# A change to a kernel

A Trainium2 kernel in Tile for eight cores. Each change is traced through the code before it is run; then its result is given, and at the end why.

## The inputs

From the reference program:

~~~python
kernel_name = 'mk_xattn_ffn_d2_seqx_r2_599342'
~~~

The reference program's inputs, by name, type and shape, before any split over the cores:

~~~text
x: bfloat16 [8, 100, 512]
ctx_1024: bfloat16 [8, 722, 512]
L0_xattn_w_q: bfloat16 [512, 512]
L0_xattn_w_k: bfloat16 [512, 512]
L0_xattn_w_v: bfloat16 [512, 512]
L0_xattn_w_o: bfloat16 [512, 512]
L0_ffn_gate_w: bfloat16 [8, 512]
L0_ffn_balance_bias: bfloat16 [8]
L0_ffn_w1: bfloat16 [8, 1024, 512]
L0_ffn_w2: bfloat16 [8, 512, 1024]
L1_xattn_Wq: bfloat16 [512, 512]
L1_xattn_bq: bfloat16 [512]
L1_xattn_Wk: bfloat16 [512, 512]
L1_xattn_bk: bfloat16 [512]
L1_xattn_Wv: bfloat16 [512, 512]
L1_xattn_bv: bfloat16 [512]
L1_xattn_Wo: bfloat16 [512, 512]
L1_xattn_bo: bfloat16 [512]
L1_ffn_Wg: bfloat16 [8, 512]
L1_ffn_ln_scale: bfloat16 [8, 512]
L1_ffn_ln_bias: bfloat16 [8, 512]
L1_ffn_W1: bfloat16 [8, 512, 128]
L1_ffn_b1: bfloat16 [8, 128]
L1_ffn_W2: bfloat16 [8, 128, 512]
L1_ffn_b2: bfloat16 [8, 512]
~~~

## The kernel

This version passes the check below.

~~~python
from concourse import mybir, bass
from concourse.masks import make_identity
BF = mybir.dt.bfloat16
F32 = mybir.dt.float32
U32 = mybir.dt.uint32
AF = mybir.ActivationFunctionType
OP = mybir.AluOpType
AX = mybir.AxisListType
ET = mybir.EngineType
CORES = ("core_a", "core_b", "hbm")
T = 100
D = 512
NK = 722
NKP = 768
KL = NK - 640
HK = 361
NH = 16
E = 8
GROUPS = [list(range(8))]
SCALE = 1.0 / (32.0 ** 0.5)
SHIFT = 32.0
SUM_LO, SUM_HI = 1e-28, 1e34
def input_shard_spec():
    return {
        "x": (CORES, None, None),
        "ctx_1024": (CORES, None, None),
        "L0_ffn_w1": (CORES, None, None),
        "L0_ffn_w2": (CORES, None, None),
    }
def kernel(tc, ins, outs):
    nc = tc.nc
    with tc.sbuf_pool(name="sb", bufs=1) as sb, \
         tc.sbuf_pool(name="rot", bufs=2) as rot, \
         tc.psum_pool(name="ps", bufs=1) as ps, \
         tc.manual_schedule(engines={ET.PE, ET.Activation, ET.DVE, ET.Pool}):
        body(tc, nc, ins, outs, sb, rot, ps)
def body(tc, nc, ins, outs, sb, rot, ps):
    def one(shape=(128, 512), dt=F32):
        return ps.tile(list(shape), dt, name="one", tag="one", bufs=3)
    def two():
        return ps.tile([128, 2, 512], F32, name="two", tag="two", bufs=2)
    def acc_bank():
        return ps.tile([128, 512], F32, name="acc", tag="acc", bufs=1)
    turn_no = [0]
    def flat():
        turn_no[0] += 1
        return two()[:, 0, :] if turn_no[0] % 5 in (2, 4) else one()[:]
    def load_t(src, rows, name, eng=nc.sync):
        t = sb.tile([128, src.shape[-1] // 128, rows], BF, name=name)
        eng.dma_start_transpose(out=t[:], in_=src)
        return t
    ctx = ins["ctx_1024"]
    CA = 368
    ctxT = sb.tile([128, 4, NKP], BF, name="ctxT")
    nc.sync.dma_start_transpose(out=ctxT[:, :, 0:CA], in_=ctx[0, 0:CA, :])
    wk, wq = ins["L0_xattn_w_k"], ins["L0_xattn_w_q"]
    wk0 = [load_t(wk[0:256, :], 256, "wk00")]
    xb = sb.tile([T, D], BF, name="xb")
    nc.scalar.dma_start(out=xb[:], in_=ins["x"][0])
    ct2 = sb.tile([2, D], BF, name="ct2")
    nc.scalar.dma_start(out=ct2[:], in_=ctx[0, 720:722, :])
    nc.sync.dma_start_transpose(out=ctxT[:, :, CA:720], in_=ctx[0, CA:720, :])
    wq0 = [load_t(wq[0:256, :], 256, "wq00")]
    wk0.append(load_t(wk[256:512, :], 256, "wk01"))
    wq0.append(load_t(wq[256:512, :], 256, "wq01"))
    wv0 = load_t(ins["L0_xattn_w_v"][:, :], 512, "wv0")
    wo0 = load_t(ins["L0_xattn_w_o"][:, :], 512, "wo0")
    wv1 = load_t(ins["L1_xattn_Wv"][:, :], 512, "wv1")
    w1T = load_t(ins["L0_ffn_w1"][0], 1024, "w1T")
    w2T = load_t(ins["L0_ffn_w2"][0], 512, "w2T")
    wk1 = load_t(ins["L1_xattn_Wk"][:, :], 512, "wk1")
    wq1 = load_t(ins["L1_xattn_Wq"][:, :], 512, "wq1")
    wo1 = load_t(ins["L1_xattn_Wo"][:, :], 512, "wo1")
    W1f = sb.tile([128, E, 4, 128], BF, name="W1f")
    W2f = sb.tile([128, E, D], BF, name="W2f")
    nc.scalar.preload_act_table_set("natural_log_exp_and_others")
    ident = sb.tile([128, 128], BF, name="ident")
    make_identity(nc, ident[:])
    ones = sb.tile([128, 512], BF, name="ones")
    nc.vector.memset(ones[:], 1.0)
    nc.vector.memset(ctxT[:, :, NK:NKP], 0.0)
    pts = [sb.tile([128, 12, 128], BF, name=f"pt{i}") for i in range(6)]
    for t in pts:
        nc.vector.memset(t[:, :, T:128], 0.0)
    small = sb.tile([32, D], BF, name="small")
    for i, nm in enumerate(("L0_ffn_gate_w", "L1_ffn_Wg", "L1_ffn_ln_scale", "L1_ffn_ln_bias")):
        nc.gpsimd.dma_start(out=small[8 * i:8 * i + 8, :], in_=ins[nm][:, :])
    small2 = sb.tile([20, 128], BF, name="small2")
    for i, nm in enumerate(("L1_xattn_bq", "L1_xattn_bk", "L1_xattn_bv")):
        nc.gpsimd.dma_start(out=small2[4 * i:4 * i + 4, :], in_=ins[nm][:].rearrange("(a b) -> a b", b=128))
    nc.gpsimd.dma_start(out=small2[12:20, :], in_=ins["L1_ffn_b1"][:, :])
    k0, k1 = [sb.tile([128, 4, NKP], BF, name=n) for n in ("k0", "k1")]
    v0, v1 = [sb.tile([128, 6, NH, 33], BF, name=n) for n in ("v0", "v1")]
    oTs = [sb.tile([128, 4, 128], BF, name=f"oT{i}") for i in range(2)]
    for o in oTs:
        nc.gpsimd.memset(o[:, :, T:128], 0.0)
    for k in (k0, k1):
        nc.gpsimd.memset(k[:, :, NK:NKP], 0.0)
    for v in (v0, v1):
        nc.gpsimd.memset(v[:, :, :, 32:33], 1.0)
    bo_all = sb.tile([T, D], BF, name="bo_all")
    nc.gpsimd.dma_start(out=bo_all[:], in_=ins["L1_xattn_bo"][:].rearrange("(a b) -> a b", a=1).to_broadcast([T, D]))
    b2 = sb.tile([8, D], BF, name="b2")
    nc.gpsimd.dma_start(out=b2[:], in_=ins["L1_ffn_b2"][:, :])
    bal = sb.tile([1, E], BF, name="bal")
    nc.gpsimd.dma_start(out=bal[:], in_=ins["L0_ffn_balance_bias"][:].rearrange("(a b) -> a b", a=1))
    iota8 = sb.tile([T, E], F32, name="iota8")
    nc.gpsimd.iota(iota8[:], pattern=[[1, E]], base=0, channel_multiplier=0, allow_small_or_imprecise_dtypes=True)
    def warm(n, p=None):
        if p is None:
            p = one()
        for i in range(n):
            nc.tensor.matmul(p[:], lhsT=ones[:, 0:128], rhs=ones[:], start=True, stop=True)
    def ln_stats(stats, mv=None, rstd=None):
        if mv is None:
            mv = rot.tile([T, 2], F32, name="bnmv")
            rstd = rot.tile([T, 1], F32, name="rstd")
        nc.vector.bn_aggr(mv[:], stats[:].rearrange("p a b -> p (a b)"))
        lv = rot.tile([T, 1], F32, name="bnlv")
        nc.scalar.activation(lv[:], mv[:, 1:2], AF.Ln, bias=1e-5)
        nc.scalar.activation(rstd[:], lv[:], AF.Exp, scale=-0.5)
        return mv, rstd
    def ln_apply(src, mv, rstd, xh, parts=2):
        n = D // parts
        for c in range(parts):
            cols = slice(n * c, n * c + n)
            nc.vector.tensor_scalar(xh[:, cols], src[:, cols], mv[:, 0:1], rstd[:], op0=OP.subtract, op1=OP.mult)
    def transpose_half(xh, xT, c, pairs=False, p=None):
        p = one([128, 2, T], BF) if p is None else p
        for k in range(2):
            cols = bass.ds(256 * c + k, 128, step=2) if pairs else slice((2 * c + k) * 128, (2 * c + k + 1) * 128)
            nc.tensor.transpose(p[:, k, :], xh[:, cols], ident[0:T, 0:T])
        nc.vector.tensor_copy(xT[:, 2 * c:2 * c + 2, :], p[:])
    def transpose_x(xh, xT):
        for c in range(2):
            transpose_half(xh, xT, c)
    def q_piece(q, xT, w, wo, o, n, bias):
        p = one([128, n, T])
        for i in range(n):
            for k in range(4):
                nc.tensor.matmul(p[:, i, :], lhsT=w[:, k, wo + 128 * i:wo + 128 * i + 128], rhs=xT[:, k, :],
                                 start=(k == 0), stop=(k == 3))
        if bias is None:
            nc.vector.tensor_copy(q[:, o:o + n, :], p[:])
        else:
            nc.vector.tensor_tensor(q[:, o:o + n, :], p[:], bias[:, o:o + n].unsqueeze(2).to_broadcast([128, n, T]),
                                    op=OP.add)
    def k_mm(c, w, wo, p=None, ks=range(4)):
        if p is None:
            p = one()
        for k in ks:
            nc.tensor.matmul(p[:, 0:HK], lhsT=w[:, k, wo:wo + 128], rhs=ctxT[:, k, HK * c:HK * c + HK],
                             start=(k == 0), stop=(k == 3))
        return p
    def k_ev(kT, o, c, p, bias, eng):
        dst = kT[:, o, HK * c:HK * c + HK]
        if bias is None and eng == "act":
            nc.scalar.copy(dst, p[:, 0:HK])
        elif bias is None:
            nc.vector.tensor_copy(dst, p[:, 0:HK])
        elif eng == "act":
            nc.scalar.activation(dst, p[:, 0:HK], AF.Identity, bias=bias[:, o:o + 1])
        else:
            nc.vector.tensor_scalar(dst, p[:, 0:HK], bias[:, o:o + 1], None, op0=OP.add)
    def k_piece(kT, o, w, wo, bias, eng):
        for c in range(2):
            k_ev(kT, o, c, k_mm(c, w, wo), bias, eng)
    def v_mm(i, w, p=None, ks=range(4)):
        if p is None:
            p = one()
        for k in ks:
            nc.tensor.matmul(p[:], lhsT=ctxT[:, k, 128 * i:128 * i + 128], rhs=w[:, k, :], start=(k == 0),
                             stop=(k == 3))
        return p
    def v_ev(v, i, p, eng):
        dst = v[:, i, :, 0:32]
        src = p[:].rearrange("p (h d) -> p h d", d=32)
        if eng == "act":
            nc.scalar.copy(dst, src)
        else:
            nc.vector.tensor_copy(dst, src)
    class Attn:
        def __init__(self, l, qT, kT, v, w, resid, vbias):
            self.l, self.qT, self.kT, self.v, self.w = l, qT, kT, v, w
            self.resid, self.vbias = resid, vbias
            self.oT = oTs[int(l)]
            self.at = sb.tile([T, NH, 32], BF, name="at" + l)
            self.rec = sb.tile([T, NH], F32, name="rec" + l)
            self.mv = sb.tile([T, 2], F32, name="mv" + l)
            self.rstd = sb.tile([T, 1], F32, name="rstd" + l)
            self.xo = sb.tile([T, D], F32, name="xo" + l)
            self.xh = sb.tile([T, D], BF, name="xh" + l)
            self.xT = sb.tile([128, 4, T], BF, name="xT" + l)
        def scores(self, p, split=()):
            g, jj = p // 2, 2 * (p % 2)
            pt = pts[p % 6]
            banks, tiles = {}, {}
            for j in range(2):
                if j in split:
                    banks[j] = [one(), one()]
                else:
                    tiles[j] = two()
                    banks[j] = [tiles[j][:, c, :] for c in range(2)]
            for i in range(6):
                for j in range(2):
                    rows = slice(32 * (jj + j), 32 * (jj + j) + 32)
                    c, s = divmod(i, 3)
                    nc.tensor.matmul(banks[j][c][:, s * T:(s + 1) * T], lhsT=self.kT[rows, g, 128 * i:128 * i + 128],
                                     rhs=self.qT[rows, g, :], start=True, stop=True)
            for j in range(2):
                if j in split:
                    for c in range(2):
                        nc.scalar.activation(pt[:, 6 * j + 3 * c:6 * j + 3 * c + 3, 0:T],
                                             banks[j][c][:, 0:3 * T].rearrange("p (s t) -> p s t", s=3), AF.Exp,
                                             bias=-SHIFT, scale=SCALE)
                else:
                    nc.scalar.activation(pt[:, 6 * j:6 * j + 6, 0:T].rearrange("p (c s) t -> p c s t", c=2),
                                         tiles[j][:, :, 0:3 * T].rearrange("p c (s t) -> p c s t", s=3), AF.Exp,
                                         bias=-SHIFT, scale=SCALE)
        SEG = ((0, 8), (8, 12), (12, 16))
        def values(self, p):
            if p == 6:
                self.acc = one([128, 4, 33])
            elif p in (0, 4):
                self.acc = ps.tile([128, 8, 33], F32, name="acc", tag="acc", bufs=1)
            base = {0: 0, 1: 0, 2: 8, 3: 12}[p // 2] if p >= 4 else 0
            for j in range(2):
                h = 2 * p + j
                for i in range(6):
                    r = KL if i == 5 else 128
                    nc.tensor.matmul(self.acc[:, h - base, :], lhsT=pts[p % 6][0:r, 6 * j + i, :],
                                     rhs=self.v[0:r, i, h, :], start=(i == 0), stop=(i == 5))
        def normalize(self, seg):
            a, b = self.SEG[seg]
            o = self.acc
            nc.vector.reciprocal(self.rec[:, a:b], o[0:T, 0:b - a, 32])
            nc.vector.tensor_tensor(self.at[:, a:b, :], o[0:T, 0:b - a, 0:32],
                                    self.rec[:, a:b].unsqueeze(2).to_broadcast([T, b - a, 32]), op=OP.mult)
        def turn(self, g, n):
            p = one([128, n, T], BF)
            flat = self.at[:].rearrange("t h d -> t (h d)")
            for i in range(n):
                nc.tensor.transpose(p[:, i, :], flat[:, (g + i) * 128:(g + i + 1) * 128], ident[0:T, 0:T])
            dst = self.oT[:, g:g + n, 0:T]
            if self.vbias is None:
                nc.vector.tensor_copy(dst, p[:])
            else:
                nc.vector.tensor_tensor(dst, p[:], self.vbias[:, g:g + n].unsqueeze(2).to_broadcast([128, n, T]),
                                        op=OP.add)
        def count(self):
            self.cb = rot.tile([T, 2, NH], BF, name="cntb")
            nc.gpsimd.tensor_scalar(self.cb[:, 0, :], self.rec[:], 1.0 / SUM_HI, None, op0=OP.is_lt)
            nc.gpsimd.tensor_scalar(self.cb[:, 1, :], self.rec[:], 1.0 / SUM_LO, None, op0=OP.is_gt)
        def flag(self):
            p = one()
            nc.tensor.matmul(p[0:1, 0:2 * NH], lhsT=ones[0:T, 0:1], rhs=self.cb[:].rearrange("t a h -> t (a h)"),
                             start=True, stop=True)
            self.fp = p
        def flag_reduce(self):
            fl = sb.tile([1, 1], mybir.dt.int32, name="flag" + self.l)
            nc.vector.tensor_reduce(out=fl[:], in_=self.fp[0:1, 0:2 * NH], axis=AX.X, op=OP.max)
            return fl
        def o_start(self):
            self.ph = [two(), two()]
            for half in range(2):
                for n, r in enumerate(self.resid):
                    nc.tensor.matmul(self.ph[half][:, 0, 0:256], lhsT=ident[0:T, :],
                                     rhs=r[:, 256 * half:256 * half + 256], start=(n == 0), stop=False)
        def o_part(self, g, half):
            cols = slice(256 * half, 256 * half + 256)
            nc.tensor.matmul(self.ph[half][:, 0, 0:256], lhsT=self.oT[:, g, :], rhs=self.w[:, g, cols],
                             start=False, stop=(g == 3))
        def o_parts(self, gs):
            for g in gs:
                for half in range(2):
                    self.o_part(g, half)
        def o_second(self, gs, copy=nc.scalar.copy):
            self.stats = rot.tile([T, 2, 6], F32, name="bnst")
            for half in range(2):
                for g in gs:
                    self.o_part(g, half)
                p = self.ph[half][0:T, 0, 0:256]
                nc.vector.bn_stats(self.stats[:, half, :], p)
                copy(self.xo[:, 256 * half:256 * half + 256], p)
        def norm_a(self):
            ln_stats(self.stats, self.mv, self.rstd)
        def norm_b(self):
            ln_apply(self.xo[:], self.mv, self.rstd, self.xh)
        def norm_c(self):
            transpose_x(self.xh, self.xT)
        def true_max(self):
            flat = self.at[:].rearrange("t h d -> t (h d)")
            with tc.For_i(0, 4) as g:
                gs = bass.ds(g, 1)
                qg = rot.tile([128, T], BF, name="qg_fb", bufs=1)
                kg = rot.tile([128, NK], BF, name="kg_fb", bufs=1)
                vg = rot.tile([128, 6, 4, 33], BF, name="vg_fb", bufs=1)
                ag = rot.tile([T, 128], BF, name="ag_fb", bufs=1)
                nc.gpsimd.tensor_copy(qg[:], self.qT[:, gs, :].rearrange("p a t -> p (a t)"))
                nc.gpsimd.tensor_copy(kg[:], self.kT[:, gs, 0:NK].rearrange("p a t -> p (a t)"))
                nc.gpsimd.tensor_copy(vg[:], self.v[:, :, bass.ds(4 * g, 4), :])
                for j in range(4):
                    rows = slice(32 * j, 32 * j + 32)
                    p = two()
                    for c in range(2):
                        nc.tensor.matmul(p[0:T, c, 0:HK], lhsT=qg[rows, :], rhs=kg[rows, HK * c:HK * c + HK],
                                         start=True, stop=True)
                    nm = rot.tile([T, 1], F32, name="nm_fb")
                    nc.vector.tensor_reduce(out=nm[:], in_=p[0:T, :, 0:HK], axis=AX.XY, op=OP.max, negate=True)
                    nc.gpsimd.tensor_scalar(nm[:], nm[:], SCALE, None, op0=OP.mult)
                    pr = rot.tile([T, NK], BF, name="pr_fb", bufs=1)
                    sm = rot.tile([T, 1], F32, name="sm_fb")
                    nc.scalar.activation(pr[:].rearrange("p (c t) -> p c t", c=2), p[0:T, :, 0:HK], AF.Exp,
                                         bias=nm[:], scale=SCALE, accum_out=sm[:])
                    nc.vector.reciprocal(sm[:], sm[:])
                    pT = one([128, 6, T], BF)
                    for i in range(6):
                        r = KL if i == 5 else 128
                        nc.tensor.transpose(pT[0:r, i, :], pr[:, 128 * i:128 * i + r], ident[0:T, 0:T])
                    pTs = rot.tile([128, 6, T], BF, name="pTs_fb", bufs=1)
                    nc.scalar.copy(pTs[:, 0:5, :], pT[:, 0:5, :])
                    nc.scalar.copy(pTs[0:KL, 5, :], pT[0:KL, 5, :])
                    o = one()
                    for i in range(6):
                        r = KL if i == 5 else 128
                        nc.tensor.matmul(o[0:T, 0:32], lhsT=pTs[0:r, i, :], rhs=vg[0:r, i, j, 0:32],
                                         start=(i == 0), stop=(i == 5))
                    nc.vector.tensor_scalar(ag[:, rows], o[0:T, 0:32], sm[:], None, op0=OP.mult)
                nc.gpsimd.tensor_copy(flat[:, bass.ds(128 * g, 128)], ag[:])
            self.turn(0, 2)
            self.turn(2, 2)
            self.o_start()
            self.o_parts((0, 1))
            self.o_second((2, 3), nc.vector.tensor_copy)
            nc.vector.bn_aggr(self.mv[:], self.stats[:].rearrange("p a b -> p (a b)"))
            lv = rot.tile([T, 1], F32, name="lv_fb")
            nc.scalar.activation(lv[:], self.mv[:, 1:2], AF.Ln, bias=1e-5)
            rstd = rot.tile([T, 1], F32, name="rstd_fb")
            nc.scalar.activation(rstd[:], lv[:], AF.Exp, scale=-0.5)
            nc.vector.tensor_copy(self.rstd[:], rstd[:])
        def fallback(self, fl):
            bad = nc.values_load(fl[0:1, 0:1], min_val=0, max_val=1 << 20, skip_runtime_bounds_check_because="count")
            with tc.If(bad != 0):
                self.true_max()
    warm(9)
    q0 = sb.tile([128, 4, T], BF, name="q0")
    xha = sb.tile([T, D], BF, name="xha")
    xTa = sb.tile([128, 4, T], BF, name="xTa")
    sta = rot.tile([T, 2, 6], F32, name="bnst")
    for c in range(2):
        nc.vector.bn_stats(sta[:, c, :], xb[:, 256 * c:256 * c + 256])
    mva, rsa = ln_stats(sta)
    ln_apply(xb[:], mva, rsa, xha)
    pct = one([128, 4, 2], BF)
    for k in range(4):
        nc.tensor.transpose(pct[:, k, :], ct2[:, k * 128:(k + 1) * 128], ident[0:2, 0:2])
    nc.vector.tensor_copy(ctxT[:, :, 720:722], pct[:])
    k_ev(k0, 0, 0, k_mm(0, wk0[0], 0), None, "dve")
    k_ev(k0, 1, 0, k_mm(0, wk0[0], 128, acc_bank()), None, "act")
    transpose_x(xha, xTa)
    k_ev(k0, 0, 1, k_mm(1, wk0[0], 0), None, "dve")
    p = acc_bank()[:].rearrange("p (a b) -> p a b", b=16)[:, 0:18, :].bitcast(BF)
    for k in range(4):
        nc.tensor.transpose(p[:, k, :], small[:, k * 128:(k + 1) * 128], ident[0:32, 0:32])
    for k in range(4):
        nc.tensor.transpose(p[:, 4 + k, :], small[:, bass.ds(256 * (k // 2) + k % 2, 128, step=2)], ident[0:32, 0:32])
    nc.tensor.transpose(p[:, 8, 0:20], small2[:], ident[0:20, 0:20])
    smT = sb.tile([128, 4, 32], BF, name="smT")
    nc.scalar.copy(smT[:], p[:, 0:4, :])
    smTs = sb.tile([128, 4, 32], BF, name="smTs")
    nc.scalar.copy(smTs[:], p[:, 4:8, :])
    s2T = sb.tile([128, 20], F32, name="s2T")
    nc.scalar.copy(s2T[:], p[:, 8, 0:20])
    q_piece(q0, xTa, wq0[0], 0, 0, 2, None)
    k_ev(k0, 1, 1, k_mm(1, wk0[0], 128), None, "act")
    a0 = Attn("0", q0, k0, v0, wo0, [xb], None)
    a0.scores(0)
    k_piece(k0, 2, wk0[1], 0, None, "dve")
    a0.scores(1)
    q_piece(q0, xTa, wq0[1], 0, 2, 2, None)
    k_ev(k0, 3, 0, k_mm(0, wk0[1], 128), None, "dve")
    a0.scores(2)
    k_ev(k0, 3, 1, k_mm(1, wk0[1], 128), None, "dve")
    v_ev(v0, 0, v_mm(0, wv0), "dve")
    a0.scores(3)
    for i in (1, 2):
        v_ev(v0, i, v_mm(i, wv0), "dve")
    a0.scores(4)
    for i in (3, 4):
        v_ev(v0, i, v_mm(i, wv0), "dve")
    a0.scores(5)
    v_ev(v0, 5, v_mm(5, wv0), "dve")
    v_ev(v1, 0, v_mm(0, wv1), "act")
    a0.values(0)
    a0.values(1)
    a0.scores(6)
    a0.values(2)
    a0.values(3)
    a0.normalize(0)
    a0.scores(7)
    a0.values(4)
    a0.values(5)
    a0.turn(0, 2)
    a0.normalize(1)
    a0.values(6)
    a0.values(7)
    a0.normalize(2)
    a0.count()
    a0.o_start()
    a0.turn(2, 1)
    a0.o_parts((0,))
    a0.turn(3, 1)
    a0.o_parts((1,))
    a0.flag()
    a0.o_parts((2,))
    fl0 = a0.flag_reduce()
    a0.o_second((3,))
    pv = v_mm(1, wv1, acc_bank())
    a0.norm_a()
    a0.fallback(fl0)
    a0.norm_b()
    v_ev(v1, 1, pv, "act")
    v_ev(v1, 2, v_mm(2, wv1), "act")
    a0.norm_c()
    x1, xT1 = a0.xo, a0.xT
    xall = sb.tile([128, E, 4 * T], BF, name="xall")
    with tc.collective(replica_groups=GROUPS, shared_outs=[xall[:]], sems=1) as cc:
        (recv,) = cc.sems
        inc = cc.remote_dma_broadcast_einops(xall[:], xT1[:].rearrange("p k t -> p (k t)"), remote_sem=recv,
                                             repeat="R p f -> S p R f")
        cc.wait_inc(recv, inc, acquire=[xall[:]])
    v_ev(v1, 3, v_mm(3, wv1, acc_bank()), "act")
    lg0 = sb.tile([T, E], F32, name="lg0")
    p = one()
    for k in range(4):
        nc.tensor.matmul(p[0:T, 0:E], lhsT=xT1[:, k, :], rhs=smT[:, k, 0:8], start=(k == 0), stop=False)
    nc.tensor.matmul(p[0:T, 0:E], lhsT=ones[0:1, 0:T], rhs=bal[:], start=False, stop=True)
    nc.vector.tensor_copy(lg0[:], p[0:T, 0:E])
    m8 = sb.tile([T, 8], F32, name="m8")
    i8 = sb.tile([T, 8], U32, name="i8")
    nc.vector.max_with_indices(m8[:], i8[:], lg0[:])
    ex = sb.tile([T, 2], F32, name="ex")
    nc.scalar.activation(ex[:], m8[:, 0:2], AF.Exp, scale=-1.0)
    i8f = sb.tile([T, 8], F32, name="i8f")
    nc.vector.tensor_copy(i8f[:], i8[:])
    sg = sb.tile([T, 2], F32, name="sg")
    nc.vector.tensor_scalar(sg[:], ex[:], 1.0, None, op0=OP.add)
    nc.vector.reciprocal(sg[:], sg[:])
    den = sb.tile([T, 1], F32, name="den")
    nc.vector.tensor_scalar(den[:], sg[:, 0:1], sg[:, 1:2], 1e-6, op0=OP.add, op1=OP.add)
    nc.vector.reciprocal(den[:], den[:])
    nc.vector.tensor_scalar(sg[:], sg[:], den[:], None, op0=OP.mult)
    c0 = sb.tile([T, E], F32, name="c0")
    c1 = sb.tile([T, E], F32, name="c1")
    nc.vector.tensor_scalar(c0[:], iota8[:], i8f[:, 0:1], sg[:, 0:1], op0=OP.is_equal, op1=OP.mult)
    nc.vector.tensor_scalar(c1[:], iota8[:], i8f[:, 1:2], sg[:, 1:2], op0=OP.is_equal, op1=OP.mult)
    combb = sb.tile([T, E], BF, name="combb")
    nc.vector.tensor_tensor(combb[:], c0[:], c1[:], op=OP.add)
    for i in (4, 5):
        v_ev(v1, i, v_mm(i, wv1), "act")
    def spread(src, c, p):
        for e in range(4 * c, 4 * c + 4):
            nc.tensor.matmul(p[:, (e % 4) * T:(e % 4 + 1) * T], lhsT=src[:, e:e + 1].to_broadcast([T, 128]),
                             rhs=ident[0:T, 0:T], start=True, stop=True)
        return p[:, 0:4 * T].rearrange("p (e t) -> p e t", t=T)
    xav = xall[:].rearrange("p r (k t) -> p r k t", k=4)
    hT = sb.tile([128, 8, 800], BF, name="hT")
    def h_piece(m):
        for c in range(2):
            p = flat()
            for k in range(4):
                nc.tensor.matmul(p[:, 0:400], lhsT=w1T[:, k, m * 128:(m + 1) * 128],
                                 rhs=xav[:, 4 * c:4 * c + 4, k, :], start=(k == 0), stop=(k == 3))
            nc.scalar.activation(hT[:, m, 400 * c:400 * c + 400], p[:, 0:400], AF.Silu)
    h_piece(0)
    for c in range(2):
        nc.scalar.dma_start(out=W1f[:, :, 2 * c:2 * c + 2, :],
                            in_=ins["L1_ffn_W1"][:, 256 * c:256 * c + 256, :].rearrange("e (p k) h -> p e k h", k=2))
    cb = sb.tile([128, E, T], BF, name="cb")
    for c in range(2):
        nc.vector.tensor_copy(cb[:, 4 * c:4 * c + 4, :], spread(combb, c, acc_bank()))
        if c == 0:
            h_piece(1)
    cball = sb.tile([128, E, T], BF, name="cball")
    with tc.collective(replica_groups=GROUPS, shared_outs=[cball[:]], sems=1) as cc:
        (recv,) = cc.sems
        inc = cc.remote_dma_broadcast_einops(cball[:], cb[:], remote_sem=recv, rearrange="R p S t -> S p R t")
        cc.wait_inc(recv, inc, acquire=[cball[:]])
    W1s = sb.tile([128, E, 4, 128], BF, name="W1s")
    lnsb = sb.tile([128, E, 4], BF, name="lnsb")
    nc.gpsimd.tensor_copy(lnsb[:], smTs[:, :, 16:24].rearrange("p k e -> p e k"))
    for e in range(E):
        nc.gpsimd.tensor_tensor(W1s[:, e], W1f[:, e], lnsb[:, e, :].unsqueeze(2).to_broadcast([128, 4, 128]),
                                op=OP.mult)
    for m in range(2, 8):
        h_piece(m)
        if m == 4:
            nc.scalar.dma_start(out=W2f[:], in_=ins["L1_ffn_W2"].rearrange("e h d -> h e d"))
    nc.scalar.preload_act_table_set("natural_log_exp_and_others")
    def split(src, l, eng=nc.vector):
        hi, lo = [sb.tile([T, D], BF, name=n + l) for n in ("hi", "lo")]
        eng.tensor_copy(hi[:], src[:])
        eng.tensor_tensor(lo[:], src[:], hi[:], op=OP.subtract)
        return [hi, lo]
    x1s = split(x1, "1")
    x2 = sb.tile([T, D], F32, name="x2")
    st2 = rot.tile([T, 4, 6], F32, name="bnst2")
    def y_piece(dt, yT, slot):
        for c in range(2):
            p = flat()
            for m in range(8):
                nc.tensor.matmul(p[:, 0:400], lhsT=w2T[:, m, dt * 128:(dt + 1) * 128],
                                 rhs=hT[:, m, 400 * c:400 * c + 400], start=(m == 0), stop=(m == 7))
            nc.vector.tensor_tensor(yT[:, 4 * c:4 * c + 4, slot, :],
                                    p[:, 0:400].rearrange("p (s t) -> p s t", t=T),
                                    cball[:, 4 * c:4 * c + 4, :], op=OP.mult)
    def send_back(yT, yall):
        with tc.collective(replica_groups=GROUPS, shared_outs=[yall[:]], sems=1) as cc:
            (recv,) = cc.sems
            inc = cc.remote_dma_broadcast_einops(yall[:].rearrange("p r k t -> p r (k t)"),
                                                 yT[:].rearrange("p r k t -> p r (k t)"), remote_sem=recv,
                                                 rearrange="R p S f -> S p R f")
            cc.wait_inc(recv, inc, acquire=[yall[:]])
    def combine(dts, ys):
        p = one()
        cols = slice(dts[0] * 128, (dts[-1] + 1) * 128)
        n = 128 * len(dts)
        for i, r in enumerate(x1s):
            nc.tensor.matmul(p[0:T, 0:n], lhsT=ident[0:T, 0:T], rhs=r[:, cols], start=(i == 0), stop=False)
        for s, dt in enumerate(dts):
            terms = ys(s)
            for i, y in enumerate(terms):
                nc.tensor.matmul(p[0:T, s * 128:(s + 1) * 128], lhsT=y, rhs=ident[:], start=False,
                                 stop=(i == len(terms) - 1 and dt == dts[-1]))
        for s, dt in enumerate(dts):
            nc.vector.bn_stats(st2[:, dt, :], p[0:T, s * 128:(s + 1) * 128])
        nc.scalar.copy(x2[:, cols], p[0:T, 0:n])
    parts = ((0, 1), (2,), (3,))
    yTs = [sb.tile([128, E, len(d), T], BF, name=f"yT{i}") for i, d in enumerate(parts)]
    yalls = [sb.tile([128, E, len(d), T], BF, name=f"yall{i}") for i, d in enumerate(parts)]
    ysum = sb.tile([128, 3, T], BF, name="ysum")
    def sum_experts(i):
        k = parts[i][0]
        with nc.allow_low_precision("sum of eight bf16 terms, of which two are not zero"):
            nc.vector.tensor_reduce(out=ysum[:, k:k + len(parts[i]), :], in_=yalls[i][:].rearrange("p r k t -> p k t r"),
                                    axis=AX.X, op=OP.add)
    y_piece(0, yTs[0], 0)
    y_piece(1, yTs[0], 1)
    send_back(yTs[0], yalls[0])
    y_piece(2, yTs[1], 0)
    send_back(yTs[1], yalls[1])
    sum_experts(0)
    y_piece(3, yTs[2], 0)
    send_back(yTs[2], yalls[2])
    sum_experts(1)
    kb = s2T[:, 4:8]
    def k1_half(o, c, eng):
        k_ev(k1, o, c, k_mm(c, wk1, 128 * o), kb, eng)
    def hidden_bias(es):
        for e in es:
            for k in range(4):
                nc.tensor.matmul(phb[:, e:e + 1], lhsT=W1f[:, e, k, :], rhs=smTs[:, k, 24 + e:25 + e],
                                 start=(k == 0), stop=(k == 3))
    k1_half(0, 0, "act")
    k1_half(0, 1, "act")
    combine((0, 1, 2), lambda s: [ysum[:, s, :]])
    combine((3,), lambda s: [yalls[2][:, e, 0, :] for e in range(E)])
    xhb = sb.tile([T, D], BF, name="xhb")
    xTb = sb.tile([128, 4, T], BF, name="xTb")
    mvb, rsb = ln_stats(st2)
    k1_half(1, 0, "act")
    ln_apply(x2[:], mvb, rsb, xhb)
    k1_half(1, 1, "act")
    phb = acc_bank()
    transpose_half(xhb, xTb, 0)
    hidden_bias((0, 1))
    transpose_half(xhb, xTb, 1)
    hidden_bias((2, 3))
    pk = k_mm(0, wk1, 256, None, (0, 1))
    q1 = sb.tile([128, 4, T], BF, name="q1")
    q_piece(q1, xTb, wq1, 0, 0, 2, s2T[:, 0:4])
    k_ev(k1, 2, 0, k_mm(0, wk1, 256, pk, (2, 3)), kb, "dve")
    bvf = s2T[:, 8:12]
    a1 = Attn("1", q1, k1, v1, wo1, None, bvf)
    hidden_bias((4, 5))
    a1.scores(0)
    hidden_bias((6, 7))
    q_piece(q1, xTb, wq1, 256, 2, 2, s2T[:, 0:4])
    a1.scores(1, (0,))
    hbT = sb.tile([128, E], BF, name="hbT")
    nc.vector.tensor_tensor(hbT[:], phb[:, 0:E], s2T[:, 12:20], op=OP.add)
    a1.scores(2, (1,))
    nc.gpsimd.tensor_tensor(a1.xo[:], x2[:], bo_all[:], op=OP.add)
    a1.resid = split(a1.xo, "2", nc.gpsimd)
    k1_half(2, 1, "dve")
    a1.values(0)
    a1.scores(3)
    k1_half(3, 0, "dve")
    a1.scores(4, (0,))
    a1.values(1)
    k1_half(3, 1, "dve")
    a1.scores(5, (1,))
    a1.values(2)
    p = one([128, 128], BF)
    nc.tensor.transpose(p[0:E, :], hbT[:], ident[:])
    hb = sb.tile([E, 128], BF, name="hb")
    nc.vector.tensor_copy(hb[:], p[0:E, :])
    a1.scores(6)
    a1.values(3)
    warm(1)
    a1.normalize(0)
    oneh = sb.tile([E, E, T], BF, name="oneh")
    nc.gpsimd.tensor_copy(oneh[:], ident[0:E, 0:E].unsqueeze(2).to_broadcast([E, E, T]))
    a1.scores(7, (0,))
    warm(1)
    a1.values(4)
    a1.turn(0, 2)
    a1.values(5)
    a1.normalize(1)
    a1.values(6)
    a1.values(7)
    a1.normalize(2)
    a1.count()
    a1.o_start()
    a1.turn(2, 1)
    a1.o_parts((0,))
    a1.turn(3, 1)
    a1.o_parts((1,))
    a1.flag()
    a1.o_parts((2,))
    fl1 = a1.flag_reduce()
    a1.o_second((3,))
    warm(5, acc_bank())
    a1.norm_a()
    a1.fallback(fl1)
    a1.norm_b()
    x3, xT3 = a1.xo, a1.xT
    gl = sb.tile([128, E, T], BF, name="gl")
    gm = sb.tile([128, E, T], BF, name="gm")
    phs = [one(), one()]
    for c in range(2):
        nc.tensor.matmul(phs[c][:, 0:400], lhsT=hb[:], rhs=oneh[:, 4 * c:4 * c + 4, :], start=True, stop=False)
    transpose_half(a1.xh, a1.xT, 0, True)
    transpose_half(a1.xh, a1.xT, 1, True,
                   two()[:, 0, 0:T].bitcast(BF).rearrange("p (a b) -> p a b", b=T))
    def hidden(c, es, ks=range(4)):
        p = phs[c]
        for e in es:
            for k in ks:
                nc.tensor.matmul(p[:, (e % 4) * T:(e % 4 + 1) * T], lhsT=W1s[:, e, k, :], rhs=xT3[:, k, :],
                                 start=False, stop=(k == 3 and e == 4 * c + 3))
    hidden(0, range(4), (0, 1))
    p = acc_bank()
    for k in range(4):
        nc.tensor.matmul(p[0:T, 0:E], lhsT=xT3[:, k, :], rhs=smTs[:, k, 8:16], start=(k == 0), stop=(k == 3))
    n8 = sb.tile([T, 8], F32, name="n8")
    j8 = sb.tile([T, 8], U32, name="j8")
    nc.vector.max_with_indices(n8[:], j8[:], p[0:T, 0:E])
    sel = sb.tile([T, E], BF, name="sel")
    nc.vector.tensor_scalar(sel[:], iota8[:], j8[:, 0:1], None, op0=OP.is_equal)
    def gelu(c):
        nc.scalar.activation(gl[:, 4 * c:4 * c + 4, :].rearrange("p e t -> p (e t)"), phs[c][:, 0:400], AF.Gelu)
    hidden(0, range(4), (2, 3))
    gelu(0)
    hidden(1, (4, 5))
    pst = two()[:].rearrange("p a b -> p (a b)").bitcast(BF)
    nc.tensor.transpose(pst[0:E, 0:T], sel[:], ident[0:T, 0:T])
    pms = [spread(sel, 0, one()[:])]
    selT = sb.tile([E, T], BF, name="selT")
    nc.vector.tensor_copy(selT[:], pst[0:E, 0:T])
    hidden(1, (6, 7))
    gelu(1)
    pms.append(spread(sel, 1, acc_bank()[:]))
    for c in range(4):
        nc.vector.tensor_tensor(gm[:, 2 * c:2 * c + 2, :], pms[c // 2][:, 2 * (c % 2):2 * (c % 2) + 2, :],
                                gl[:, 2 * c:2 * c + 2, :], op=OP.mult)
    HD = D // 2
    po = [two()[:, 0, :], two()[:, 0, :]]
    for half in range(2):
        cols = slice(half * HD, (half + 1) * HD)
        nc.tensor.matmul(po[half][0:T, 0:HD], lhsT=selT[:], rhs=b2[:, cols], start=True, stop=False)
    for c, half in ((0, 0), (1, 0), (2, 0), (3, 0), (0, 1), (1, 1), (2, 1), (3, 1)):
        for e in range(2 * c, 2 * c + 2):
            nc.tensor.matmul(po[half][0:T, 0:HD], lhsT=gm[:, e, :], rhs=W2f[:, e, half * HD:(half + 1) * HD],
                             start=False, stop=(e == E - 1))
    x4 = [sb.tile([T, HD], BF, name=f"x4{half}") for half in range(2)]
    oall = [sb.tile([128, E, HD], BF, name=f"oall{half}") for half in range(2)]
    with tc.collective(replica_groups=GROUPS, shared_outs=[o[0:T] for o in oall], sems=2) as cc:
        incs = []
        for half in range(2):
            nc.vector.tensor_tensor(x4[half][:], po[half][0:T, 0:HD], x3[:, half * HD:(half + 1) * HD], op=OP.add)
            incs.append(cc.remote_dma_broadcast_einops(oall[half][0:T], x4[half][:], remote_sem=cc.sems[half],
                                                       repeat="R p f -> S p R f"))
        for half in range(2):
            cc.wait_inc(cc.sems[half], incs[half], acquire=[oall[half][0:T]])
    for half, eng in enumerate((nc.sync, nc.scalar)):
        cols = slice(half * HD, (half + 1) * HD)
        eng.dma_start(out=outs[0][:, :, cols].rearrange("r p f -> p r f"), in_=oall[half][0:T])
~~~

## The check

Each version is built for the chip and then run in the instruction-level simulator with its race detector on. The run must end, and the outputs must be finite and agree with the reference within bounds. A version can fail by a data race, a semaphore race, a deadlock, NaN or inf, wrong values, a read of memory that it has not written, or a refusal by the build. The simulator fills memory that was never written with NaN and refuses most reads of bytes that still belong to an earlier tile. Tile gives a tile its slot at its first write; tiles of one tag take their slots in the order in which the code first writes them, while other ready work may be reordered; a deadlock over slots is found when the kernel is built.

## Change 1, to the kernel above

~~~diff
--- before.py
+++ after.py
@@ -299,6 +299,8 @@
                 nc.gpsimd.tensor_copy(qg[:], self.qT[:, gs, :].rearrange("p a t -> p (a t)"))
                 nc.gpsimd.tensor_copy(kg[:], self.kT[:, gs, 0:NK].rearrange("p a t -> p (a t)"))
                 nc.gpsimd.tensor_copy(vg[:], self.v[:, :, bass.ds(4 * g, 4), :])
+                sm = rot.tile([T, 4], F32, name="sm_fb", bufs=1)
+                o = one([128, 4, 32])
                 for j in range(4):
                     rows = slice(32 * j, 32 * j + 32)
                     p = two()
@@ -308,27 +310,24 @@
                     nm = rot.tile([T, 1], F32, name="nm_fb")
                     nc.vector.tensor_reduce(out=nm[:], in_=p[0:T, :, 0:HK], axis=AX.XY, op=OP.max, negate=True)
                     nc.gpsimd.tensor_scalar(nm[:], nm[:], SCALE, None, op0=OP.mult)
-                    pr = rot.tile([T, NK], BF, name="pr_fb", bufs=1)
-                    sm = rot.tile([T, 1], F32, name="sm_fb")
-                    nc.scalar.activation(pr[:].rearrange("p (c t) -> p c t", c=2), p[0:T, :, 0:HK], AF.Exp,
-                                         bias=nm[:], scale=SCALE, accum_out=sm[:])
-                    nc.vector.reciprocal(sm[:], sm[:])
+                    pr = rot.tile([T, NKP], BF, name="pr_fb", bufs=1)
+                    nc.gpsimd.memset(pr[:, NK:NKP], 0.0)
+                    nc.scalar.activation(pr[:, 0:NK].rearrange("p (c t) -> p c t", c=2), p[0:T, :, 0:HK], AF.Exp,
+                                         bias=nm[:], scale=SCALE, accum_out=sm[:, j:j + 1])
                     pT = one([128, 6, T], BF)
                     for i in range(6):
-                        r = KL if i == 5 else 128
-                        nc.tensor.transpose(pT[0:r, i, :], pr[:, 128 * i:128 * i + r], ident[0:T, 0:T])
+                        nc.tensor.transpose(pT[:, i, :], pr[:, 128 * i:128 * i + 128], ident[0:T, 0:T])
                     pTs = rot.tile([128, 6, T], BF, name="pTs_fb", bufs=1)
-                    nc.scalar.copy(pTs[:, 0:5, :], pT[:, 0:5, :])
-                    nc.scalar.copy(pTs[0:KL, 5, :], pT[0:KL, 5, :])
-                    o = one()
+                    nc.vector.tensor_copy(pTs[:], pT[:])
                     for i in range(6):
                         r = KL if i == 5 else 128
-                        nc.tensor.matmul(o[0:T, 0:32], lhsT=pTs[0:r, i, :], rhs=vg[0:r, i, j, 0:32],
+                        nc.tensor.matmul(o[0:T, j, :], lhsT=pTs[0:r, i, :], rhs=vg[0:r, i, j, 0:32],
                                          start=(i == 0), stop=(i == 5))
-                    nc.vector.tensor_scalar(ag[:, rows], o[0:T, 0:32], sm[:], None, op0=OP.mult)
+                nc.vector.reciprocal(sm[:], sm[:])
+                nc.vector.tensor_tensor(ag[:].rearrange("t (h d) -> t h d", h=4), o[0:T],
+                                        sm[:].unsqueeze(2).to_broadcast([T, 4, 32]), op=OP.mult)
                 nc.gpsimd.tensor_copy(flat[:, bass.ds(128 * g, 128)], ag[:])
-            self.turn(0, 2)
-            self.turn(2, 2)
+            self.turn(0, 4)
             self.o_start()
             self.o_parts((0, 1))
             self.o_second((2, 3), nc.vector.tensor_copy)
~~~

### Trace

1. The diff, hunk by hunk.
   - Before the `j` loop: `sm` becomes one `[T, 4]` F32 tile (tag `sm_fb`, `bufs=1`), and `o = one([128, 4, 32])` becomes one PSUM tile of tag `one` for all four heads.
   - In the loop: `pr` widens from `NK` to `NKP` columns with a Pool memset of 722:768; the Exp writes `pr[:, 0:NK]` and `accum_out=sm[:, j:j + 1]`; the per-head reciprocal goes.
   - The six transposes all produce 128 rows; the two ACT copies into `pTs` become one DVE copy.
   - The value matmuls write `o[0:T, j, :]`.
   - After the loop: one reciprocal over `sm` and one DVE multiply into `ag`.
   - `turn(0, 2)` and `turn(2, 2)` become `turn(0, 4)`.

2. Does tag `one`, with `bufs=3`, run out while `o` lives? A tile takes its slot at first write, not at `one(...)`. First writes in one trip of `g` are: transposes into pT(0), matmul j=0 into `o`, then pT(1), pT(2), pT(3). Say pT(0) takes s0, `o` s1, pT(1) s2. pT(0) is released once `nc.vector.tensor_copy(pTs[:], pT[:])` of j=0 is done, so pT(2) takes s0. At pT(3), `o` still holds s1, and its j=3 matmuls need pT(3). Slot s2 is free after the j=1 copy. With slots drawn from a free pool, pT(3) takes s2 and there is no cycle. Strict rotation would have pointed pT(3) at s1 and closed a cycle; slots are taken from whichever are free, so that reading does not hold.

3. Which `one` tiles are live when the fallback begins? Layer 0: `flag()` fills `self.fp`, and `flag_reduce()` reads it before `o_second`; `pv` sits in `acc_bank()`, tag `acc`, which `true_max` does not touch. Layer 1: `warm(5, acc_bank())` also uses `acc`, and `phs` comes afterwards. All three slots can be free on entry. The multiply reads `o` at the end of each trip, so the next trip inherits no holder.

4. Do engine queues block one another? PE order per `j`: score matmuls, transposes, value matmuls. ACT has only the Exp. Pool has the `nm` scaling, then the memset of `pr`. DVE has the max, then the `pTs` copy. The memset for j=1 needs the single `pr` slot, released by the j=0 transposes, which precede the j=1 score matmuls on PE and wait on nothing from j=1. The `pTs` copy for j=1 waits for the j=0 value matmuls, also earlier on PE. The DVE max of j=1 follows the j=0 copy, whose inputs come from the j=0 transposes. For j=3 the same holds, with the reciprocal and multiply behind the last copy on DVE. No cycle.

5. Are the new bytes of `pr` written before PE reads them? i=5 reads columns 640:768. The Exp writes 0:722 as 2 × 361, and `nc.gpsimd.memset(pr[:, NK:NKP], 0.0)` writes 722:768, over all T rows. Both are tracked producers of the same tile. The memset target is SBUF, legal on Pool. `pr` is read whole and written whole on every `j`.

6. Are the full-height transposes legal? Input `[100, 128]`, identity `[100, 100]`, output `[128, 100]` bf16. The output of slice `i` begins at 200·i bytes, a multiple of 4, with an even count of 100. The Trainium skill warns that 2-byte transposes write pairs as 4-byte words; here each pair is an aligned word, so elements land at their own addresses. Six slices take 1200 bytes, inside a 2 KiB bank. Each transpose clears that bank's bits but not its data, and nothing accumulates in it.

7. Does the DVE copy read anything unwritten? It reads `pT` over 128 × 6 × 100. Rows 82:128 of slice 5 are now the transposed zeros from `pr`. A narrow PSUM read by DVE is allowed, and the output is SBUF. The i=5 matmul still uses `r = KL` = 82 rows, so the padding is not contracted.

8. Four groups now share one bank; can head j=1 damage head 0? Each group runs i=0..5 on PE in full before the next begins. Group j=1's `start=True` clears written bits over the bank, not data. The Trainium skill says open groups break when another `first_mm` clears them; here group 0 is closed. Group j writes columns 32j:32j+32, and its i=1..5 find their own bits set by i=0. After j=3 all 128 columns hold finished sums on partitions 0:100. The multiply reads only `o[0:T]`, so partitions 100:128 stay unread. Values hold.

9. Scale and layout. `sm` column j is written by the Exp of head j, and the reciprocal runs after all four, in place. `ag[:].rearrange("t (h d) -> t h d", h=4)` puts head j at columns 32j, the old `rows`. `sm[:].unsqueeze(2).to_broadcast([T, 4, 32])` matches `[100, 4, 32]`. The multiply has one PSUM input, `o`, which respects the limit of one for VectorE. The reciprocal-to-multiply dependence on DVE is through a tracked tile, so its wait is generated. `sm` with one buffer is next written in the following trip of `g`, after that multiply.

10. `turn(0, 4)`: a tile of `[128, 4, 100]` bf16 is 800 bytes. `self.oT[:, 0:4, 0:T]` and, in layer 1, `vbias[:, 0:4]` cover the same four groups as the two old calls. `flat` has all four column blocks after the loop.

11. Space in SBUF is tight, so it is added in bytes, each tile rounded to 32. Pool `sb`:
   - through the weights, `W1f` and `W2f`: 71680;
   - `ident`, `ones`, `pts`, `small`, `small2`: 20992, giving 92672;
   - k, v, `oT`: 27008, giving 119680;
   - `bo_all`, `b2`, `bal`, `iota8`, `xb`, `ct2`: 4160, giving 123840;
   - two Attn objects and flags: 10112, giving 133952;
   - from `q0` to `combb`: 9952, giving 143904;
   - from `hT` to `x2`: 30400, giving 174304;
   - from `yT` to `oall`: 30656, giving 204960.

   Pool `rot` adds 640 outside the fallback and 6496 inside before the change: 212096. After it, `pr` rises from 1472 to 1536 and `sm_fb` falls from 64 to 32, giving 212128. The limit of about 208 KiB is about 212,800, so about 700 bytes remain.

12. Weighing: no fault was met. The riskiest new access is `o` held across four `pT` tiles with three slots. It closes on the release of pT(1) by `nc.vector.tensor_copy(pTs[:], pT[:])` before pT(3) is first written. Whether the guarded block runs depends on the data, but it is built either way, and its arithmetic agrees with the old form. The forecast is that the version passes.

Verdict before the run: it passes the check (chance of passing: 86 in 100).

### Result

The version passed the check.

## Why change 1 passed

A near version deadlocked:

~~~text
concourse.bass_interp.DeadlockException: Deadlock detected!
Tile acc_664 (needed by I-643, BassTileConditionalBlock from kernel.py::342) is waiting for a slot of tag 'acc' (without tag= or offset=, a tile's tag is its name) of pool 'ps' (bufs=1); all of that tag's slots are held by acc_627.
If the tiles on a line above must be live at the same time, raise bufs= for their tag or give some of them another tag.
Core 0, ins I-793, InstTensorScalarPtr from kernel.py::127 deadlocked waiting for instruction I-792, InstTensorCopy from kernel.py::339 to complete in instruction I-793
[cut]
~~~

From that version to this one:

~~~diff
--- before.py
+++ after.py
@@ -301,5 +301,5 @@
                 nc.gpsimd.tensor_copy(vg[:], self.v[:, :, bass.ds(4 * g, 4), :])
                 sm = rot.tile([T, 4], F32, name="sm_fb", bufs=1)
-                o = ps.tile([128, 4, 32], F32, name="acc", tag="acc", bufs=1)
+                o = one([128, 4, 32])
                 for j in range(4):
                     rows = slice(32 * j, 32 * j + 32)
~~~

The place most likely to break was the slot for `o`, held across all four heads while other tiles of its tag come and go, inside a conditional block that itself needs slots.

In the near version `o` was `ps.tile([128, 4, 32], F32, name="acc", tag="acc", bufs=1)`. In layer 0 the code writes `pv = v_mm(1, wv1, acc_bank())` before `a0.fallback(fl0)` and reads it only after, in `v_ev(v1, 1, pv, "act")`. That bank is therefore live across the block. The message agrees: `acc_664`, needed by `BassTileConditionalBlock`, waits for the one slot of tag `acc`, held by `acc_627` (by the code `pv`, the only `acc` tile written before a fallback and read after it). The reader, on ACT, follows the block in program order, which `manual_schedule` fixes there, and the block waits for the reader's release, which is a cycle.

`o = one([128, 4, 32])` moves the accumulator to tag `one`, with three slots. No `one` tile is live across either fallback: `self.fp` is read by `flag_reduce()` earlier, and `phs` comes later. Inside a trip `o` keeps one slot and the `pT` tiles share the other two, each released by `nc.vector.tensor_copy(pTs[:], pT[:])`. The rule, that a conditional block needs its slots free while outer tiles still hold theirs, comes from the message; the lifetimes come from the code.

On a chip. No chip run of this version is shown, and a pass in the simulator leaves that open.

The trace in hindsight. The forecast was right. Step 3 decided it: no tile of tag `one` is live across the fallback, and it placed `pv` in `acc`. Step 3's "`acc`, which `true_max` does not touch" is true of this version and stands. Step 11's "about 700 bytes remain" also stands on a recount. Take its item "two Attn objects and flags: 10112": per object `at` 1024, `rec` 64, `mv` 32, `rstd` 32, `xo` 2048, `xh` 1024, `xT` 800 make 5024, and a 32-byte flag 5056; two give 10112, so the item holds. Step 2 assumed slots come from whichever are free; the pass is consistent with that. The pass settles the space doubt. Whether the guarded arithmetic was executed is not shown.

To carry over. When a tile inside a `tc.If` body is given a tag, check which tiles of that tag are written before the block and read after it; with `bufs=1`, one such tile deadlocks the build if its reader is held behind the block, as `manual_schedule` holds it here.
